# A change to a kernel

A Trainium2 kernel in raw Bass. Each change is traced through the code before it is run; then its result is given, and at the end why.

## The inputs

From the reference program:

~~~python
kernel_name = 'mk_early_fusion_d1_tok_img768_r4_a2e494'
~~~

The reference program's inputs, by name, type and shape:

~~~text
x: float32 [64, 1, 96, 96]
txt: float32 [64, 128, 192]
L0_tok_W: float32 [192, 256]
L0_attn_ln_g: float32 [192]
L0_attn_ln_b: float32 [192]
L0_attn_W_qkv: float32 [192, 576]
L0_attn_b_qkv: float32 [576]
L0_attn_qn_g: float32 [16]
L0_attn_qn_b: float32 [16]
L0_attn_kn_g: float32 [16]
L0_attn_kn_b: float32 [16]
L0_attn_W_proj: float32 [192, 192]
L0_attn_b_proj: float32 [192]
L0_ffn_gumbel_weights: float32 [3]
L0_ffn_n1l_g: float32 [192]
L0_ffn_n1l_b: float32 [192]
L0_ffn_n1s_g: float32 [192]
L0_ffn_n1s_b: float32 [192]
L0_ffn_w_qkv: float32 [192, 576]
L0_ffn_w_proj: float32 [192, 192]
L0_ffn_b_proj: float32 [192]
L0_ffn_n2l_g: float32 [192]
L0_ffn_n2l_b: float32 [192]
L0_ffn_n2s_g: float32 [192]
L0_ffn_n2s_b: float32 [192]
L0_ffn_w_fc1: float32 [192, 768]
L0_ffn_b_fc1: float32 [768]
L0_ffn_w_fc2: float32 [768, 192]
L0_ffn_b_fc2: float32 [192]
~~~

## The kernel

This version passes the check below. Parts that the changes do not touch are left out, as marked.

~~~python
from contextlib import ExitStack
import concourse.bass as bass
from concourse import mybir
F32 = mybir.dt.float32
F16 = mybir.dt.float16
ALU = mybir.AluOpType
ACT = mybir.ActivationFunctionType
AX_X = mybir.AxisListType.X
BATCH = 64
IMG = 36
TXT = 128
SEQ = IMG + TXT
D = 192
H = 12
HD = D // H
PK = 256
HID = 4 * D
EPS = 1e-5
PAIRS = BATCH // 2
LARGE = PAIRS // 2
KEEP = (D, D // 2, D // 3)
P = 128
C = 3
IMG_AT = (0, 64)
IMG_END = 64 + IMG
KT = D // 2
LO = D - P
BLK = 64
NPT = H // 2
HG = 3
NHG = H // HG
TILES = C * NHG
WS = 64.0
SCALE = HD ** -0.5
LOW_ROW = 32
NHT = HID // P
def heads_of(g):
    h = 2 * HG * (g // 2) + g % 2
    return slice(h, h + 2 * HG - 1, 2)
def at(n, per, k):
    if isinstance(n, int):
        return n * per + k
    j, off = n
    return j * (2 * per) + (off * per + k)
def later(n, k):
    return not isinstance(n, int) or n >= k
def build(nc, a):
    ctx = ExitStack()
    with ctx:
        def sb(name, shape, dt=F32):
            return ctx.enter_context(nc.sbuf_tensor(name, shape, dt))
        def sem(name):
            return ctx.enter_context(nc.semaphore(name))
        def sems(name):
            return [sem(f"{name}{i}") for i in range(2)]
        h1_dram = nc.dram_tensor("h1_scratch", [PAIRS, P, C * D], F32, kind="Internal").ap()
        x2_dram = nc.dram_tensor("x2_scratch", [PAIRS, P, C * D], F32, kind="Internal").ap()
        bank = [ctx.enter_context(nc.psum_tensor(f"bank{i}", [P, 512], F32)) for i in range(8)]
        SM = [bank[0], bank[1]]
        SE = [bank[2], bank[3]]
        TP = [bank[4], bank[5]]
        G0, G1 = bank[6], bank[7]
        QK_BANK = (G0, G1, G0)
        V_BANK = ((G1, 0), (G1, D), (G0, 0))
        O_BANK = (SE[0], SE[1], SE[0])
        Y_BANK = ((SE[1], 0), (SE[1], D), (SE[0], 0))
        def half(b):
            return b[:, :].bitcast(F16)
        def item(b):
            return half(TP[b])[:, 0:NPT * SEQ].rearrange("p (t s) -> p t s", t=NPT)
        idf = sb("idf", [P, P])
        idh = sb("idh", [P, P], F16)
# ... lines 73 to 107 left out
        ks = sb("ks", [P, C * H, BLK], F16)
        qT = [sb(f"qT{i}", [P, NPT, 2 * SEQ], F16) for i in range(2)]
        kT = [sb(f"kT{i}", [P, NPT, 2 * SEQ], F16) for i in range(2)]
        v1 = [sb(f"v1_{i}", [P, C, H, 32]) for i in range(2)]
        negmax = sb("negmax", [P, C, H])
        probs = sb("probs", [P, C, H, SEQ])
        oT = sb("oT", [P, 3, C, P])
        rden = sb("rden", [P, C, H])
# ... lines 116 to 149 left out
        s_qhi, s_khi, s_qlo, s_klo, s_mz = sem("q_hi"), sem("k_hi"), sem("q_lo"), sem("k_lo"), sem("shift_cleared")
        s_ktpe, s_kt, s_qtpe, s_qt = sem("k_transposed"), sem("kT_ready"), sem("q_transposed"), sem("qT_ready")
        s_sc, s_mx = sem("scores_for_max"), sem("max_taken")
        s_mh, s_ml = sem("max_hi"), sem("max_lo")
        s_qmpe, s_qm = sem("shifted_q_transposed"), sem("shifted_qT_ready")
# ... lines 155 to 167 left out
        UNITS = 2 * PAIRS
        def kind(n):
            if not 0 <= n < UNITS:
                return None
            return "A" if n < PAIRS else "L" if n < PAIRS + LARGE else "S"
        def run_steps(eng, step):
            n = -2
            while n <= UNITS:
                kinds = [kind(n + i) for i in (-1, 0, 1, 2)]
                end = n
                while [kind(end + i) for i in (-1, 0, 1, 2)] == kinds:
                    end += 1
                pairs = (end - n) // 2
                if n < 2 or n % 2 or pairs < 2:
                    step(n, n % 2, *kinds)
                    n += 1
                else:
                    with eng.Fori(n // 2, n // 2 + pairs) as j:
                        for u in range(2):
                            step((j, u), u, *kinds)
                    n += 2 * pairs
        def plus(n, k):
            return n + k if isinstance(n, int) else (n[0], n[1] + k)
        def pair_of(n, k):
            base = 0 if k == "A" else PAIRS
            return n - base if isinstance(n, int) else n[0] * 2 + (n[1] - base)
        def run_mlp(eng, mstep):
            for lo, hi, k in ((0, LARGE, "L"), (LARGE, PAIRS, "S")):
                n = lo
                for _ in range(2):
                    mstep(n, n % 2, k, k)
                    n += 1
                with eng.Fori(n // 2, (hi - 2) // 2) as j:
                    for u in range(2):
                        mstep((j, u), u, k, k)
                mstep(hi - 2, 0, k, k)
                mstep(hi - 1, 1, k, "S" if hi < PAIRS else None)
        def at_parity(n, per):
            return per * (n // 2 + 1) if isinstance(n, int) else n[0] * per + per * (n[1] // 2 + 1)
        def hin_count(n):
            return 16 * (n // 2 + 1 - PAIRS // 2) if isinstance(n, int) else \
                n[0] * 16 + 16 * (n[1] // 2 + 1 - PAIRS // 2)
        def resx_count(n):
            return at(n, C, C - C * PAIRS)
        def mlp_at(m, k, per, c):
            return at(m, per, c) if k == "L" else at(m, 3 * per, c - 2 * per * LARGE)
        def branch_parity(m, k, br):
            off = m if isinstance(m, int) else m[1]
            return (off if k == "L" else off + br) % 2
        @block.sync
        def _(sp):
            n_w = 0
            def load(dst, src):
                sp.dma_start(dst, src).then_inc(s_w, 16)
            def load_rows(dst, src):
                load(dst[:, 0, :], src[0:P, :])
                load(dst[0:LO, 1, :], src[P:D, :])
                load(dst[LO:P, 1, :], src[P:D, :])
# ... lines 226 to 245 left out
            def index(p):
                return p if isinstance(p, int) else sp.snap(p)
# ... lines 248 to 260 left out
            def store_unit(n, u, k):
                p = index(pair_of(n, k))
                sp.wait_ge(s_y, at(n, C, C))
                dst = h1_dram if k == "A" else x2_dram
                sp.dma_start(dst[bass.ds(p, 1), :, :].rearrange("o p f -> p (o f)"),
                             outb[u][:, :, :].rearrange("p c d -> p (c d)")).then_inc(s_stored[u], 16)
            def step(n, u, ko, kb, kf, kp):
                if kp:
                    load_unit(plus(n, 2), u, kp)
                if ko:
                    store_unit(plus(n, -1), 1 - u, ko)
            sp.wait_ge(s_zero, 1)
            run_steps(sp, step)
            for u in range(2):
                sp.wait_ge(s_stored[u], 16 * PAIRS)
            def mload(m, u):
                p = index(m if isinstance(m, int) else m[0] * 2 + m[1])
                for dst, src, s in ((x2in, x2_dram, s_mx2), (h1in, h1_dram, s_mh1)):
                    sp.dma_start(dst[u][:, :, :].rearrange("p c d -> p (c d)"),
                                 src[bass.ds(p, 1), :, :].rearrange("o p f -> p (o f)")).then_inc(s[u], 16)
            def mstep(m, u, kb, kf):
                if kf:
                    mload(plus(m, 1), 1 - u)
                p = index(m if isinstance(m, int) else m[0] * 2 + m[1])
                sp.wait_ge(m_y, at(m, 3, 3))
                both = a["out"].rearrange("(q b) s d -> q b s d", b=2)[bass.ds(p, 1), :, :, :]\
                    .rearrange("q b s d -> (q b) s d")
                sp.dma_start(both[:, IMG:SEQ, :].rearrange("b t d -> t b d"), outb[u][:, 0:2, :])\
                    .then_inc(s_out[u], 16)
                for b in range(2):
                    sp.dma_start(both[b:b + 1, 0:IMG, :].rearrange("b t d -> t (b d)"),
                                 outb[u][IMG_AT[b]:IMG_AT[b] + IMG, 2, :]).then_inc(s_out[u], 16)
# ... lines 293 to 297 left out
        def _(pool):
# ... lines 299 to 322 left out
            def power(n):
                pool.wait_ge(s_ve, at(n, 2, 2))
                nc.gpsimd.tensor_tensor(rstd[:, :, :], ve[:, :, :],
                                        neghalf[:, 0:2 * C].rearrange("p (a c) -> p a c", a=2),
                                        ALU.pow).then_inc(s_rstd, 1)
            def residual(n, u, k):
                pool.wait_ge(s_xn, at(n, C, C))
                if k == "A":
                    pool.wait_ge(s_tokin[u], at_parity(n, 32))
                    pool.wait_ge(s_toksb, at(n, 1, 1))
                else:
                    pool.wait_ge(s_resx, resx_count(n))
                if later(n, 2):
                    pool.wait_ge(s_y, at(plus(n, -2), C, C))
                nc.gpsimd.tensor_tensor(resb[u][:, :, :], (hin if k == "A" else resx)[u][:, :, :],
                                        b_prj[k][:, :].unsqueeze(1).to_broadcast([P, C, D]),
                                        ALU.add).then_inc(s_resb, 1)
            def gain(n, k):
                if k != "A":
                    return
                pool.wait_ge(s_sq, at(n, 1, 1))
                nc.gpsimd.tensor_tensor(qk[:, :, :, :], qk[:, :, :, :],
                                        gains[:, :, :].unsqueeze(2).to_broadcast([P, 2, C, D]),
                                        ALU.mult).then_inc(s_qkg, 1)
            def lows(n, src, dst, s_hi, s_lo):
                pool.wait_ge(s_hi, at(n, 1, 1))
                nc.gpsimd.tensor_tensor(dst[:, :, D:2 * P], src[:, :, P:D], dst[:, :, P:D],
                                        ALU.subtract).then_inc(s_lo, 1)
                nc.gpsimd.tensor_tensor(dst[:, :, 2 * P:3 * P], src[:, :, 0:P], dst[:, :, 0:P],
                                        ALU.subtract).then_inc(s_lo, 1)
            def clear_shift(n):
                if later(n, 1):
                    pool.wait_ge(s_qmpe, at(plus(n, -1), 2, 2))
                zero = zeros[:, 0:1].unsqueeze(2).to_broadcast([P, C * H, 2])
                nc.gpsimd.tensor_tensor(qs[:, :, 2 * HD:2 * HD + 2], zero, zero, ALU.add).then_inc(s_mz, 1)
            def step(n, u, ko, kb, kf, kp):
                if kf:
                    gain(plus(n, 1), kf)
                if ko:
                    lows(plus(n, -1), on, os_, s_ohi, s_olo)
                if kf:
                    residual(plus(n, 1), 1 - u, kf)
                    clear_shift(plus(n, 1))
                if kp:
                    power(plus(n, 2))
                    lows(plus(n, 2), xn, xs, s_xhi, s_xlo)
            pool.wait_ge(s_wv, SETUP_STEPS)
            run_steps(pool, step)
            def mfront(m, u):
                pool.wait_ge(m_ve, at(m, 1, 1))
                nc.gpsimd.tensor_tensor(rstd[:, 0, :], ve[:, 0, :], neghalf[:, 0:C], ALU.pow).then_inc(m_rstd, 1)
            def mres(m, u, k):
                for s in (s_mx2, s_mh1):
                    pool.wait_ge(s[u], at_parity(m, 16))
                if later(m, 2):
                    pool.wait_ge(m_y, at(plus(m, -2), 3, 3))
                nc.gpsimd.tensor_tensor(resb[u][:, :, :], x2in[u][:, :, :], h1in[u][:, :, :],
                                        ALU.add).then_inc(m_r1, 1)
                pool.wait_ge(m_r1, at(m, 1, 1))
                nc.gpsimd.tensor_tensor(resb[u][:, :, :], resb[u][:, :, :],
                                        b_fc2[k][:, :].unsqueeze(1).to_broadcast([P, C, D]),
                                        ALU.add).then_inc(m_res, 1)
            def mstep(m, u, kb, kf):
                if kf:
                    mfront(plus(m, 1), 1 - u)
                mres(m, u, kb)
            mfront(0, 0)
            run_mlp(pool, mstep)
        @block.scalar
        def _(act):
            def tok_copy(n, u, k):
                if k != "A":
                    return
                act.wait_ge(s_tokmm, at(n, 1, 1))
                if later(n, 2):
                    act.wait_ge(s_xn, at(plus(n, -2), C, C))
                    act.wait_ge(s_resb, at(plus(n, -2), 1, 1))
                nc.scalar.activation(hin[u][0:IMG_END, 2, :], G1[0:IMG_END, 0:D], ACT.Copy).then_inc(s_toksb, 1)
            def x_high(n):
                act.wait_ge(s_xn, at(n, C, C))
                if later(n, 1):
                    act.wait_ge(s_xtpe, at(plus(n, -1), 2, 2))
                nc.scalar.activation(xs[:, :, 0:D], xn[:, :, :], ACT.Copy).then_inc(s_xhi, 1)
            def rows_copy(n, dst, s_pe, s_done, i):
                c0, cn = ((0, 2), (2, 1))[i]
                if dst is xt and i == 0 and later(n, 1):
                    act.wait_ge(s_vmm, at(plus(n, -1), 2, 2))
                act.wait_ge(s_pe, at(n, 2, i + 1))
                nc.scalar.activation(dst[:, c0:c0 + cn, :, :].rearrange("p c t n -> p (c t n)"),
                                     half(TP[i])[:, 0:3 * cn * P], ACT.Copy).then_inc(s_done, 1)
            def qk_copy(n, c):
                act.wait_ge(s_qkmm, at(n, C, c + 1))
                if c == 0 and later(n, 1):
                    act.wait_ge(s_qlo, at(plus(n, -1), 1, 1))
                nc.scalar.activation(qk[:, :, c, :],
                                     QK_BANK[c][:, 0:2 * D].rearrange("p (a d) -> p a d", a=2),
                                     ACT.Copy, scale=1.0 / WS).then_inc(s_qk, 1)
            def v_copy(n, u, chunks):
                c0, cn = chunks[0], len(chunks)
                bk, o = V_BANK[c0]
                act.wait_ge(s_vmm, at(n, 2, 1 if c0 < 2 else 2))
                if c0 == 0 and later(n, 2):
                    act.wait_ge(s_otpe, at(plus(n, -2), 2, 2))
                nc.scalar.activation(v1[u][:, c0:c0 + cn, :, 0:HD],
                                     bk[:, o:o + cn * D].rearrange("p (c h d) -> p c h d", c=cn, h=H),
                                     ACT.Copy, scale=1.0 / WS).then_inc(s_v, 1)
            def qk_square(n, k):
                if k != "A":
                    return
                act.wait_ge(s_qk, at(n, C, C))
                nc.scalar.activation(sq[:, :, :, :], qk[:, :, :, :], ACT.Square).then_inc(s_sq, 1)
            def head_power(n, k):
                if k != "A":
                    return
                act.wait_ge(s_hve, at(n, 1, 1))
                nc.scalar.activation(hrstd[:, :], hvar[:, :], ACT.Ln).then_inc(s_hln, 1)
                act.wait_ge(s_hln, at(n, 1, 1))
                nc.scalar.activation(hrstd[:, :], hrstd[:, :], ACT.Exp, scale=-0.5).then_inc(s_hrstd, 1)
            def k_high(n, k):
                if k == "A":
                    act.wait_ge(s_qkb, at(n, 1, 1))
                else:
                    act.wait_ge(s_qk, at(n, C, C))
                if later(n, 1):
                    act.wait_ge(s_ktpe, at(plus(n, -1), 2, 2))
                src = qk[:, 1, :, :].rearrange("p c (h d) -> p (c h) d", h=H).unsqueeze(2)
                nc.scalar.activation(ks[:, :, 0:2 * HD].rearrange("p g (r d) -> p g r d", r=2),
                                     src.to_broadcast([P, C * H, 2, HD]), ACT.Copy).then_inc(s_khi, 1)
            def q_high(n):
                if later(n, 1):
                    act.wait_ge(s_qmpe, at(plus(n, -1), 2, 2))
                src = qk[:, 0, :, :].rearrange("p c (h d) -> p (c h) d", h=H).unsqueeze(2)
                dst = qs[:, :, :].rearrange("p g (r d) -> p g r d", d=HD)[:, :, 0:4:3, :]
                nc.scalar.activation(dst, src.to_broadcast([P, C * H, 2, HD]), ACT.Copy,
                                     scale=SCALE).then_inc(s_qhi, 1)
            def heads_copy(n, dst, s_pe, s_done):
                act.wait_ge(s_pe, at(n, 2, 2))
                nc.scalar.activation(dst[:, :, SEQ:2 * SEQ], item(1), ACT.Copy).then_inc(s_done, 1)
            def exps(n, tiles):
                for t in tiles:
                    c, g = divmod(t, NHG)
                    rows = P if c < 2 else IMG_END
                    act.wait_ge(s_st, at(n, TILES, t + 1))
                    if t == 0 and later(n, 1):
                        act.wait_ge(s_otpe, at(plus(n, -1), 2, 2))
                    nc.scalar.activation(probs[0:rows, c, heads_of(g), :],
                                         SE[t % 2][0:rows, 0:HG * SEQ].rearrange("p (h s) -> p h s", h=HG),
                                         ACT.Exp).then_inc(s_ex, 1)
            def o_copy(n):
                for b in range(2):
                    act.wait_ge(s_otpe, at(n, 2, b + 1))
                    if b == 0 and later(n, 1):
                        act.wait_ge(s_onpe, at(plus(n, -1), C, C))
                    o = SM[b][:, 0:3 * SEQ].rearrange("p (g s) -> p g s", g=3)
                    nc.scalar.activation(oT[:, :, b, :], o[:, :, 0:TXT], ACT.Copy).then_inc(s_ot, 1)
                    nc.scalar.activation(oT[:, :, 2, IMG_AT[b]:IMG_AT[b] + IMG], o[:, :, TXT:SEQ],
                                         ACT.Copy).then_inc(s_ot, 1)
            def o_high(n):
                act.wait_ge(s_on, at(n, C, C))
                if later(n, 1):
                    act.wait_ge(s_oupe, at(plus(n, -1), 2, 2))
                nc.scalar.activation(os_[:, :, 0:D], on[:, :, :], ACT.Copy).then_inc(s_ohi, 1)
            def step(n, u, ko, kb, kf, kp):
                prev, nx, n2, v = plus(n, -1), plus(n, 1), plus(n, 2), 1 - u
                if kf:
                    qk_copy(nx, 0)
                    qk_copy(nx, 1)
                    qk_copy(nx, 2)
                    qk_square(nx, kf)
                if kp:
                    tok_copy(n2, u, kp)
                if ko:
                    o_high(prev)
                if kf:
                    head_power(nx, kf)
                if ko:
                    rows_copy(prev, ou, s_oupe, s_ou, 0)
                    rows_copy(prev, ou, s_oupe, s_ou, 1)
                if kf:
                    v_copy(nx, v, (0, 1))
                    v_copy(nx, v, (2,))
                if kb:
                    heads_copy(n, qT[u], s_qmpe, s_qm)
                if kf:
                    k_high(nx, kf)
                if kb:
                    exps(n, range(0, 6))
                if kf:
                    q_high(nx)
                if kb:
                    exps(n, range(6, 8))
                if kf:
                    heads_copy(nx, kT[v], s_ktpe, s_kt)
                if kb:
                    exps(n, range(8, 10))
                if kp:
                    x_high(n2)
                if kb:
                    exps(n, range(10, TILES))
                if kf:
                    heads_copy(nx, qT[v], s_qtpe, s_qt)
                if kb:
                    o_copy(n)
                if kp:
                    rows_copy(n2, xt, s_xtpe, s_xt, 0)
                    rows_copy(n2, xt, s_xtpe, s_xt, 1)
            act.wait_ge(s_wv, SETUP_STEPS)
            run_steps(act, step)
            def mfront(m, u):
                act.wait_ge(m_xn, at(m, C, C))
                if later(m, 1):
                    act.wait_ge(m_tpe, at(plus(m, -1), 2, 2))
                nc.scalar.activation(xs[:, :, 0:D], xn[:, :, :], ACT.Copy).then_inc(m_hi, 1)
            def gelus(m, k, branch, row):
                for t in range(NHT):
                    act.wait_ge(m_f1, mlp_at(m, k, NHT, NHT * branch + t + 1))
                    if t == 0:
                        if later(m, 1) or branch >= 2:
                            act.wait_ge(m_f2, mlp_at(m, k, 3, 3 * (branch - 1)))
                    nc.scalar.activation(gT[branch_parity(m, k, branch)][:, t, :],
                                         bank[t % 3][:, 0:C * P], ACT.Gelu,
                                         bias=b_fc1[:, row, t:t + 1], scale=1.0 / WS).then_inc(m_g, 1)
            def mstep(m, u, kb, kf):
                for br, row in enumerate((0,) if kb == "L" else (1, 2, 3)):
                    gelus(m, kb, br, row)
                    if br == 0 and kf:
                        mfront(plus(m, 1), 1 - u)
            mfront(0, 0)
            run_mlp(act, mstep)
        @block.vector
        def _(dve):
            steps = [0]
            def link(ins):
                ins.then_inc(s_wv, 1)
                steps[0] += 1
                dve.wait_ge(s_wv, steps[0])
            V = nc.vector
            link(V.memset(both_rows[:, :], 0.0))
# ... lines 561 to 564 left out
            def split(dst, raw):
                link(V.tensor_copy(dst[:, 0, :], raw[:, 0, :]))
                link(V.tensor_copy(dst[:, 2, :], raw[:, 1, :]))
                link(V.tensor_tensor(dst[:, 1, :], raw[:, 0, :], dst[:, 0, :], ALU.subtract))
                link(V.memset(dst[LO:P, 3, :], 0.0))
                link(V.tensor_tensor(dst[0:LO, 3, :], raw[0:LO, 1, :], dst[0:LO, 2, :], ALU.subtract))
            def center(t, lanes):
                v = t.rearrange("p (g d) -> p g d", d=HD)
                link(V.tensor_reduce(out=gmean[:, lanes, :], in_=v, op=ALU.add, axis=AX_X))
                link(V.tensor_scalar(gmean[:, lanes, :], gmean[:, lanes, :], 1.0 / HD, None, ALU.mult))
                link(V.tensor_tensor(v, v, gmean[:, lanes, :].unsqueeze(2).to_broadcast([P, 24, HD]),
                                     ALU.subtract))
# ... lines 577 to 636 left out
            def norm_stats(n, h, s_st, s_ag, s_v, lanes):
                for c in range(C):
                    V.bn_stats(out=stats[:, c, :], in_=h[:, c, :]).then_inc(s_st, 1)
                dve.wait_ge(s_st, at(n, C, C))
                V.memset(carrier[:, :], 0.0)
                for c in range(C):
                    V.bn_aggr(out=mv[:, c, :], in_=stats[:, c, :]).then_inc(s_ag, 1)
                dve.wait_ge(s_ag, at(n, C, C))
                for lane, (mul, add) in enumerate(lanes):
                    V.tensor_scalar(ve[:, lane, :], mv[:, :, 1], mul, add, ALU.mult, ALU.add).then_inc(s_v, 1)
            def lows(n, src, dst, s_hi, s_lo):
                dve.wait_ge(s_hi, at(n, 1, 1))
                V.tensor_tensor(dst[:, :, D:2 * P], src[:, :, P:D], dst[:, :, P:D],
                                ALU.subtract).then_inc(s_lo, 1)
                V.tensor_tensor(dst[:, :, 2 * P:3 * P], src[:, :, 0:P], dst[:, :, 0:P],
                                ALU.subtract).then_inc(s_lo, 1)
            def x_stats(n, u, k):
                if k == "A":
                    dve.wait_ge(s_tokin[u], at_parity(n, 32))
                    dve.wait_ge(s_toksb, at(n, 1, 1))
                else:
                    dve.wait_ge(s_hin[u], hin_count(n))
                norm_stats(n, hin[u], s_stats, s_aggr, s_ve, ((1.0 + EPS, EPS * EPS), (1.0, EPS)))
# ... lines 660 to 672 left out
            def head_variance(n, k):
                if k != "A":
                    return
                dve.wait_ge(s_sq, at(n, 1, 1))
                V.tensor_reduce(out=hvar[:, :], in_=sq[:, :, :, :].rearrange("p a c (h d) -> p (a c h) d", h=H),
                                op=ALU.add, axis=AX_X).then_inc(s_hvar, 1)
                dve.wait_ge(s_hvar, at(n, 1, 1))
                V.tensor_scalar(hvar[:, :], hvar[:, :], 1.0 / HD, EPS, ALU.mult, ALU.add).then_inc(s_hve, 1)
            def head_norm(n, k):
                if k != "A":
                    return
                heads = qk[:, :, :, :].rearrange("p a c (h d) -> p (a c h) d", h=H)
                dve.wait_ge(s_hrstd, at(n, 1, 1))
                V.scalar_tensor_tensor(out=newton[:, :], in0=hrstd[:, :], scalar=-0.5, in1=hrstd[:, :],
                                       op0=ALU.mult, op1=ALU.mult).then_inc(s_newton, 1)
                dve.wait_ge(s_newton, at(n, 3, 1))
                V.tensor_tensor(newton[:, :], newton[:, :], hvar[:, :], ALU.mult).then_inc(s_newton, 1)
                dve.wait_ge(s_newton, at(n, 3, 2))
                V.scalar_tensor_tensor(out=hrstd[:, :], in0=newton[:, :], scalar=1.5, in1=hrstd[:, :],
                                       op0=ALU.add, op1=ALU.mult).then_inc(s_newton, 1)
                dve.wait_ge(s_newton, at(n, 3, 3))
                dve.wait_ge(s_qkg, at(n, 1, 1))
                V.tensor_tensor(heads, heads, hrstd[:, :].unsqueeze(2).to_broadcast([P, 72, HD]),
                                ALU.mult).then_inc(s_qkn, 1)
                dve.wait_ge(s_qkn, at(n, 1, 1))
                V.tensor_tensor(qk[:, :, :, :], qk[:, :, :, :],
                                shifts[:, :, :].unsqueeze(2).to_broadcast([P, 2, C, D]),
                                ALU.add).then_inc(s_qkb, 1)
            def k_low(n):
                dve.wait_ge(s_khi, at(n, 1, 1))
                V.tensor_tensor(ks[:, :, 3 * HD:4 * HD],
                                qk[:, 1, :, :].rearrange("p c (h d) -> p (c h) d", h=H), ks[:, :, 0:HD],
                                ALU.subtract).then_inc(s_klo, 1)
            def q_low(n):
                dve.wait_ge(s_qhi, at(n, 1, 1))
                V.scalar_tensor_tensor(out=qs[:, :, HD:2 * HD],
                                       in0=qk[:, 0, :, :].rearrange("p c (h d) -> p (c h) d", h=H),
                                       scalar=SCALE, in1=qs[:, :, 0:HD], op0=ALU.mult,
                                       op1=ALU.subtract).then_inc(s_qlo, 1)
            def heads_copy(n, dst, s_pe, s_done):
                dve.wait_ge(s_pe, at(n, 2, 1))
                V.tensor_copy(dst[:, :, 0:SEQ], item(0)).then_inc(s_done, 1)
            def maxes(n, tiles):
                for t in tiles:
                    c, g = divmod(t, NHG)
                    rows = P if c < 2 else IMG_END
                    dve.wait_ge(s_sc, at(n, TILES, t + 1))
                    V.tensor_reduce(out=negmax[0:rows, c, heads_of(g)],
                                    in_=SM[t % 2][0:rows, 0:HG * SEQ].rearrange("p (h s) -> p h s", h=HG),
                                    op=ALU.max, axis=AX_X, negate=True).then_inc(s_mx, 1)
            def shift(n):
                dve.wait_ge(s_mx, at(n, TILES, TILES))
                nm = negmax[:, :, :].rearrange("p c h -> p (c h)")
                V.tensor_copy(qs[:, :, 2 * HD], nm).then_inc(s_mh, 1)
                dve.wait_ge(s_mh, at(n, 1, 1))
                V.tensor_tensor(qs[:, :, 2 * HD + 1], nm, qs[:, :, 2 * HD], ALU.subtract).then_inc(s_ml, 1)
            def o_norm(n, c):
                o = O_BANK[c][:, 0:3 * P].rearrange("p (h e) -> p h e", h=H)
                dve.wait_ge(s_onpe, at(n, C, c + 1))
                V.reciprocal(rden[:, c, :], o[:, :, HD]).then_inc(s_rden, 1)
                dve.wait_ge(s_rden, at(n, C, c + 1))
                if c == 0 and later(n, 1):
                    dve.wait_ge(s_ohi, at(plus(n, -1), 1, 1))
                V.tensor_tensor(on[:, c, :].rearrange("p (h d) -> p h d", h=H), o[:, :, 0:HD],
                                rden[:, c, :].unsqueeze(2).to_broadcast([P, H, HD]),
                                ALU.mult).then_inc(s_on, 1)
            def adds(n, u):
                dve.wait_ge(s_resb, at(n, 1, 1))
                if later(n, 2):
                    dve.wait_ge(s_stored[u], at_parity(plus(n, -2), 16))
                for c in range(C):
                    bk, o = Y_BANK[c]
                    dve.wait_ge(s_ype, at(n, 2, 1 if c < 2 else 2))
                    V.scalar_tensor_tensor(out=outb[u][:, c, :], in0=bk[:, o:o + D], scalar=1.0 / WS,
                                           in1=resb[u][:, c, :], op0=ALU.mult, op1=ALU.add).then_inc(s_y, 1)
            def step(n, u, ko, kb, kf, kp):
                prev, nx, n2, v = plus(n, -1), plus(n, 1), plus(n, 2), 1 - u
                if kb:
                    maxes(n, (0, 1))
                if ko:
                    o_norm(prev, 0)
                    o_norm(prev, 1)
                if kb:
                    maxes(n, (2, 3))
                if ko:
                    o_norm(prev, 2)
                if kb:
                    maxes(n, (4, 5))
                if kf:
                    head_variance(nx, kf)
                if kb:
                    maxes(n, (6, 7))
                    maxes(n, (8, 9))
                if kf:
                    head_norm(nx, kf)
                if kb:
                    maxes(n, (10, 11))
                    shift(n)
                if ko:
                    adds(prev, v)
                if kb:
                    heads_copy(n, qT[u], s_qmpe, s_qm)
                if kp:
                    x_stats(n2, u, kp)
                if kf:
                    k_low(nx)
                if kp:
                    x_norm(n2, u, kp)
                if kf:
                    q_low(nx)
                    heads_copy(nx, kT[v], s_ktpe, s_kt)
                if kf:
                    heads_copy(nx, qT[v], s_qtpe, s_qt)
            dve.wait_ge(s_zero, 1)
            run_steps(dve, step)
            def mfront(m, u):
                dve.wait_ge(s_mx2[u], at_parity(m, 16))
                norm_stats(m, x2in[u], m_stats, m_aggr, m_ve, ((1.0, EPS),))
                dve.wait_ge(m_rstd, at(m, 1, 1))
                if later(m, 1):
                    dve.wait_ge(m_hi, at(plus(m, -1), 1, 1))
                for c in range(C):
                    V.tensor_scalar(xn[:, c, :], x2in[u][:, c, :], mv[:, c, 0:1], rstd[:, 0, c:c + 1],
                                    ALU.subtract, ALU.mult).then_inc(m_xn, 1)
                dve.wait_ge(m_xn, at(m, C, C))
                lows(m, xn, xs, m_hi, m_lo)
            def mT_copy(m, u):
                for i, (c0, cn) in enumerate(((0, 2), (2, 1))):
                    dve.wait_ge(m_tpe, at(m, 2, i + 1))
                    V.tensor_copy(mT[:, :, :].rearrange("p t (c n) -> p c t n", c=C)[:, c0:c0 + cn, :, :],
                                  half(TP[i])[:, 0:cn * 3 * P].rearrange("p (c t n) -> p c t n", c=cn, t=3))\
                        .then_inc(m_t, 1)
            def madds(m, u, k):
                dve.wait_ge(m_res, at(m, 1, 1))
                if later(m, 2):
                    dve.wait_ge(s_out[u], at_parity(plus(m, -2), 48))
                for c in range(C):
                    dve.wait_ge(m_f2, mlp_at(m, k, C, C * (0 if k == "L" else 2) + c + 1))
                    V.tensor_tensor(outb[u][:, c, :], yacc[c][:, 0:D], resb[u][:, c, :],
                                    ALU.add).then_inc(m_y, 1)
            yacc = (bank[3], G0, G1)
            def mstep(m, u, kb, kf):
                if kf:
                    mfront(plus(m, 1), 1 - u)
                    mT_copy(plus(m, 1), 1 - u)
                madds(m, u, kb)
            mfront(0, 0)
            mT_copy(0, 0)
            run_mlp(dve, mstep)
        @block.tensor
        def _(pe):
# ... lines 824 to 845 left out
            def split_product(out, lhs, w, cols, bias=None):
                if bias is not None:
                    mm(out, both_rows[:, :], bias[:, cols], start=True, stop=False)
                for i, (t, slot) in enumerate(((0, 0), (0, 1), (2, 0), (1, 2), (1, 3))):
                    last = mm(out, lhs[:, t, :], w[:, slot, cols], start=i == 0 and bias is None, stop=i == 4)
                return last
            def transposes_rows(src, s_inc, before):
                for i, chunks in enumerate(((0, 1), (2,))):
                    before(i)
                    for m, c in enumerate(chunks):
                        for t in range(3):
                            last = tr(half(TP[i])[:, (3 * m + t) * P:(3 * m + t + 1) * P],
                                      src[:, c, t * P:(t + 1) * P], idh[:, :])
                    last.then_inc(s_inc, 1)
            def transposes_heads(src, s_inc, before):
                for b in range(2):
                    before(b)
                    r = IMG_AT[b]
                    for t in range(NPT):
                        tr(half(TP[b])[:, t * SEQ:t * SEQ + TXT],
                           src[:, H * b + 2 * t:H * b + 2 * t + 2, :].rearrange("p a k -> p (a k)"), idh[:, :])
                    for t in range(NPT):
                        last = tr(half(TP[b])[:, t * SEQ + TXT:(t + 1) * SEQ],
                                  src[r:r + IMG, 2 * H + 2 * t:2 * H + 2 * t + 2, :]
                                  .rearrange("p a k -> p (a k)"), idh[r:r + IMG, r:r + IMG])
                    last.then_inc(s_inc, 1)
            def tok(n, u, k):
                if k != "A":
                    return
                pe.wait_ge(s_tokin[u], at_parity(n, 32))
                if later(n, 1):
                    pe.wait_ge(s_qk, at(plus(n, -1), C, 2))
                for t in range(2):
                    last = mm(G1[0:IMG_END, 0:D], patches[u][:, t, :], tokw[:, t, :], start=t == 0, stop=t == 1)
                last.then_inc(s_tokmm, 1)
            def x_transposes(n):
                pe.wait_ge(s_xlo, at(n, 2, 2))
                def before(i):
                    if later(n, 1):
                        pe.wait_ge(s_qt, at(plus(n, -1), 2, 2))
                transposes_rows(xs, s_xtpe, before)
            def qk_product(n, k, c):
                if c == 0:
                    pe.wait_ge(s_xt, at(n, 2, 2))
                    if later(n, 1):
                        pe.wait_ge(s_v, at(plus(n, -1), 2, 2))
                elif c == 2:
                    pe.wait_ge(s_qk, at(n, C, 1))
                split_product(QK_BANK[c][:, 0:2 * D], xt[:, c, :, :], w_qkv[k],
                              slice(0, 2 * D), b_row[k]).then_inc(s_qkmm, 1)
            def v_product(n, k, chunks, kp):
                pe.wait_ge(s_qk, at(n, C, 2 if chunks[0] == 0 else 3))
                if kp == "A" and chunks[0] == 0:
                    pe.wait_ge(s_toksb, at(plus(n, 1), 1, 1))
                for c in chunks:
                    bk, o = V_BANK[c]
                    last = split_product(bk[:, o:o + D], xt[:, c, :, :], w_qkv[k], slice(2 * D, 3 * D),
                                         b_row[k])
                last.then_inc(s_vmm, 1)
            def k_transposes(n):
                pe.wait_ge(s_klo, at(n, 1, 1))
                def before(b):
                    if later(n, 1):
                        pe.wait_ge(s_qm, at(plus(n, -1), 2, 2))
                    else:
                        pe.wait_ge(s_xt, at(n, 2, 2))
                transposes_heads(ks, s_ktpe, before)
            def q_transposes(n):
                pe.wait_ge(s_qlo, at(n, 1, 1))
                pe.wait_ge(s_mz, at(n, 1, 1))
                def before(b):
                    pe.wait_ge(s_kt, at(n, 2, 2))
                transposes_heads(qs, s_qtpe, before)
            def scores(n, u, tiles, bank_of, keys_out, s_free, s_done):
                lhs, rhs = (kT[u], qT[u]) if keys_out else (qT[u], kT[u])
                for t in tiles:
                    c, g = divmod(t, NHG)
                    if t >= 2:
                        pe.wait_ge(s_free, at(n, TILES, t - 1))
                    for i in range(HG):
                        h = heads_of(g).start + 2 * i
                        r = BLK * (h % 2)
                        cols = slice(i * SEQ, (i + 1) * SEQ)
                        for b in ((c,) if c < 2 else (0, 1)):
                            o = SEQ * b + (0 if c < 2 else TXT)
                            m = TXT if c < 2 else BLK if b == 0 else IMG
                            if c == 2 and i == 0 and b == 0:
                                m = IMG_END
                            q = 0 if c < 2 else IMG_AT[b]
                            last = mm(bank_of[t % 2][q:q + m, cols], lhs[r:r + BLK, h // 2, o:o + m],
                                      rhs[r:r + BLK, h // 2, SEQ * b:SEQ * (b + 1)], start=True, stop=True)
                    last.then_inc(s_done, 1)
            def max_scores(n, u, tiles):
                if tiles[0] == 0:
                    pe.wait_ge(s_kt, at(n, 2, 2))
                    pe.wait_ge(s_qt, at(n, 2, 2))
                    if later(n, 1):
                        pe.wait_ge(s_ot, at(plus(n, -1), 4, 4))
                scores(n, u, tiles, SM, False, s_mx, s_sc)
            def exp_scores(n, u, tiles):
                if tiles[0] == 0:
                    if later(n, 1):
                        pe.wait_ge(s_y, at(plus(n, -1), C, C))
                    pe.wait_ge(s_qm, at(n, 2, 2))
                scores(n, u, tiles, SE, True, s_ex, s_st)
            def shift(n, ko, kf):
                pe.wait_ge(s_ml, at(n, 1, 1))
                def before(b):
                    if ko:
                        pe.wait_ge(s_ou, at(plus(n, -1), 2, 2))
                    else:
                        pe.wait_ge(s_xt, at(plus(n, 1), 2, 2))
                transposes_heads(qs, s_qmpe, before)
            def pv_text(n, u, b, groups):
                for g in groups:
                    for h in range(4 * g, 4 * g + 4):
                        q = 32 * (h % 4)
                        mm(SM[b][q:q + 32, g * SEQ:(g + 1) * SEQ], v1[u][:, b, h, :], probs[:, b, h, :],
                           start=g == 0, stop=False, tile_position=(0, q), skip_group_check=True)
            def pv_first(n, u, b):
                pe.wait_ge(s_ex, at(n, TILES, NHG * (b + 1)))
                if b == 0:
                    pe.wait_ge(s_v, at(n, 2, 2))
                pv_text(n, u, b, (0, 1, 2) if b == 0 else (0, 1))
            def pv_rest(n, u):
                pe.wait_ge(s_ex, at(n, TILES, TILES))
                pv_text(n, u, 1, (2,))
                for b in range(2):
                    r = IMG_AT[b]
                    for h in range(H):
                        g, q = h // 4, 32 * (h % 4)
                        last = mm(SM[b][q:q + 32, g * SEQ:(g + 1) * SEQ], v1[u][r:r + IMG, 2, h, :],
                                  probs[r:r + IMG, 2, h, :], start=False, stop=g == 2, tile_position=(r, q),
                                  skip_group_check=True)
                    last.then_inc(s_otpe, 1)
            def o_transposes(n, c):
                if c == 0:
                    pe.wait_ge(s_ot, at(n, 4, 4))
                elif c == 2:
                    pe.wait_ge(s_on, at(n, C, 1))
                for g in range(3):
                    last = tr(O_BANK[c][:, g * P:(g + 1) * P], oT[:, g, c, :], idf[:, :])
                last.then_inc(s_onpe, 1)
            def ou_transposes(n, kf):
                pe.wait_ge(s_olo, at(n, 2, 2))
                def before(i):
                    if kf:
                        pe.wait_ge(s_xt, at(plus(n, 2), 2, 2))
                transposes_rows(os_, s_oupe, before)
            def proj(n, k):
                pe.wait_ge(s_ou, at(n, 2, 2))
                pe.wait_ge(s_on, at(n, C, C))
                for c in range(C):
                    bk, o = Y_BANK[c]
                    last = split_product(bk[:, o:o + D], ou[:, c, :, :], w_prj[k], slice(0, D))
                    if c:
                        last.then_inc(s_ype, 1)
            def step(n, u, ko, kb, kf, kp):
                prev, nx, n2 = plus(n, -1), plus(n, 1), plus(n, 2)
                if kb:
                    max_scores(n, u, (0, 1))
                if kf:
                    qk_product(nx, kf, 0)
                    qk_product(nx, kf, 1)
                if ko:
                    o_transposes(prev, 0)
                    o_transposes(prev, 1)
                if kf:
                    qk_product(nx, kf, 2)
                if kb:
                    max_scores(n, u, (2, 3))
                if ko:
                    o_transposes(prev, 2)
                if kb:
                    max_scores(n, u, (4, 5))
                if kp:
                    tok(n2, u, kp)
                if kb:
                    max_scores(n, u, (6, 7))
                if ko:
                    ou_transposes(prev, kf)
                if kb:
                    max_scores(n, u, (8, 9))
                if ko:
                    proj(prev, ko)
                if kb:
                    max_scores(n, u, (10, 11))
                if kf:
                    v_product(nx, kf, (0, 1), kp)
                if kb:
                    shift(n, ko, kf)
                if kf:
                    v_product(nx, kf, (2,), kp)
                if kb:
                    exp_scores(n, u, range(0, 6))
                    pv_first(n, u, 0)
                    exp_scores(n, u, range(6, 8))
                if kf:
                    k_transposes(nx)
                if kb:
                    exp_scores(n, u, range(8, 10))
                    pv_first(n, u, 1)
                    exp_scores(n, u, range(10, TILES))
                if kf:
                    q_transposes(nx)
                if kb:
                    pv_rest(n, u)
                if kp:
                    x_transposes(n2)
            pe.wait_ge(s_zero, 1)
            run_steps(pe, step)
            yacc = (bank[3], G0, G1)
            def mT_transposes(m):
                pe.wait_ge(m_lo, at(m, 2, 2))
                def before(i):
                    if later(m, 1):
                        pe.wait_ge(m_t, at(plus(m, -1), 2, 2))
                transposes_rows(xs, m_tpe, before)
            def fc1(m, k, br):
                rows = D if k == "L" else KEEP[br]
                for t in range(NHT):
                    if later(m, 1) or br or t >= 3:
                        pe.wait_ge(m_g, mlp_at(m, k, NHT, NHT * br + t - 2))
                    o = bank[t % 3][:, 0:C * P]
                    cols = slice(t * P, (t + 1) * P)
                    if rows == D:
                        passes = ((0, 0), (1, 0), (0, 2), (2, 1), (3, 1))
                        r = P
                    else:
                        passes = ((0, 0), (1, 0), (0, 2))
                        r = rows
                    for i, (slot, xtile) in enumerate(passes):
                        last = mm(o, w_fc1[k][0:r, slot, cols], mT[0:r, xtile, :], start=i == 0,
                                  stop=i == len(passes) - 1)
                    last.then_inc(m_f1, 1)
            def fc2(m, k, br, n_br):
                w = w_fc2[0 if k == "L" else br + 1]
                ch = D if k == "L" else KEEP[br]
                g = gT[branch_parity(m, k, br)]
                pe.wait_ge(m_g, mlp_at(m, k, NHT, NHT * (br + 1)))
                for c in range(C):
# ... lines 1087 to 1089 left out
                    for t in range(NHT):
                        last = mm(yacc[c][:, 0:ch], g[:, t, c * P:(c + 1) * P], w[:, t, :],
                                  start=br == 0 and t == 0, stop=br == n_br - 1 and t == NHT - 1,
                                  skip_group_check=True)
                    last.then_inc(m_f2, 1)
            def mstep(m, u, kb, kf):
                n_br = 1 if kb == "L" else 3
                fc1(m, kb, 0)
                for br in range(1, n_br):
                    fc1(m, kb, br)
                    fc2(m, kb, br - 1, n_br)
                if kf:
                    mT_transposes(plus(m, 1))
                fc2(m, kb, n_br - 1, n_br)
                if kf:
                    pe.wait_ge(m_t, at(plus(m, 1), 2, 2))
# ... lines 1106 to 1108 left out
NORMS = ("attn_ln_g", "attn_ln_b", "ffn_n1l_g", "ffn_n1l_b", "ffn_n1s_g", "ffn_n1s_b",
         "ffn_n2l_g", "ffn_n2l_b", "ffn_n2s_g", "ffn_n2s_b")
SETUP_LOADS = 1 + 5 * 3 + 1 + 3 * len(NORMS) + 6 + 4
AFTER_QKV = 3 + 23 + 14 + 4
SETUP_STEPS = 104
def kernel(x, txt, L0_tok_W, L0_attn_ln_g, L0_attn_ln_b, L0_attn_W_qkv, L0_attn_b_qkv, L0_attn_qn_g,
# ... lines 1115 to 1137 left out
    a = {k: nc.dram_tensor(f"in_{k}", v.shape, mybir.dt.from_np(v.dtype), kind="ExternalInput").ap()
         for k, v in arrays.items()}
    a["out"] = nc.dram_tensor("out_0", (BATCH, SEQ, D), F32, kind="ExternalOutput").ap()
# ... lines 1141 to 1144 left out
~~~

## The check

Each version is built for the chip and then run in the instruction-level simulator with its race detector on. The run must end, and the outputs must be finite and agree with the reference within bounds. A version can fail by a data race, a semaphore race, a deadlock, NaN or inf, wrong values, a read of memory that it has not written, or a refusal by the build. The simulator fills memory that was never written with NaN and refuses most reads of bytes that still belong to an earlier tile. The race detector takes semaphore waits and drains, with what follows from them, as order. Queue order serves between TensorE's matmuls and transposes, except in the row-tile case below; on another engine it does not order a compute instruction's write after an earlier compute instruction's read, whatever the distance. It also counts as data races, when nothing orders them, two engines on one PSUM bank and 32-partition quadrant, reads included; two matmuls from different row tiles of one tiling mode into one bank and quadrant; and two Pool instructions in which different Q7 cores both read or both write the same 16 partitions, the cores being counted from each operand's start partition. A wait on an engine's compute instruction covers its earlier compute instructions. Most reads of SBUF or PSUM bytes last written under another tensor's name are refused, padding included.

## Change 1, to the kernel above

~~~diff
--- before.py
+++ after.py
@@ -356,11 +356,10 @@
                 zero = zeros[:, 0:1].unsqueeze(2).to_broadcast([P, C * H, 2])
                 nc.gpsimd.tensor_tensor(qs[:, :, 2 * HD:2 * HD + 2], zero, zero, ALU.add).then_inc(s_mz, 1)
             def step(n, u, ko, kb, kf, kp):
-                if kf:
-                    gain(plus(n, 1), kf)
                 if ko:
                     lows(plus(n, -1), on, os_, s_ohi, s_olo)
                 if kf:
+                    gain(plus(n, 1), kf)
                     residual(plus(n, 1), 1 - u, kf)
                     clear_shift(plus(n, 1))
                 if kp:
@@ -487,41 +486,36 @@
                 if kf:
                     qk_copy(nx, 0)
                     qk_copy(nx, 1)
+                if ko:
+                    o_high(prev)
+                if kf:
                     qk_copy(nx, 2)
                     qk_square(nx, kf)
                 if kp:
                     tok_copy(n2, u, kp)
                 if ko:
-                    o_high(prev)
-                if kf:
-                    head_power(nx, kf)
-                if ko:
                     rows_copy(prev, ou, s_oupe, s_ou, 0)
                     rows_copy(prev, ou, s_oupe, s_ou, 1)
                 if kf:
+                    head_power(nx, kf)
+                if kb:
+                    heads_copy(n, qT[u], s_qmpe, s_qm)
+                    exps(n, range(0, 4))
+                if kf:
                     v_copy(nx, v, (0, 1))
+                    k_high(nx, kf)
+                if kb:
+                    exps(n, range(4, 6))
+                if kf:
                     v_copy(nx, v, (2,))
-                if kb:
-                    heads_copy(n, qT[u], s_qmpe, s_qm)
-                if kf:
-                    k_high(nx, kf)
-                if kb:
-                    exps(n, range(0, 6))
-                if kf:
                     q_high(nx)
                 if kb:
                     exps(n, range(6, 8))
-                if kf:
-                    heads_copy(nx, kT[v], s_ktpe, s_kt)
-                if kb:
                     exps(n, range(8, 10))
                 if kp:
                     x_high(n2)
                 if kb:
                     exps(n, range(10, TILES))
-                if kf:
-                    heads_copy(nx, qT[v], s_qtpe, s_qt)
-                if kb:
                     o_copy(n)
                 if kp:
                     rows_copy(n2, xt, s_xtpe, s_xt, 0)
@@ -712,6 +706,9 @@
             def heads_copy(n, dst, s_pe, s_done):
                 dve.wait_ge(s_pe, at(n, 2, 1))
                 V.tensor_copy(dst[:, :, 0:SEQ], item(0)).then_inc(s_done, 1)
+            def heads_copy_1(n, dst, s_pe, s_done):
+                dve.wait_ge(s_pe, at(n, 2, 2))
+                V.tensor_copy(dst[:, :, SEQ:2 * SEQ], item(1)).then_inc(s_done, 1)
             def maxes(n, tiles):
                 for t in tiles:
                     c, g = divmod(t, NHG)
@@ -758,20 +755,19 @@
                     o_norm(prev, 2)
                 if kb:
                     maxes(n, (4, 5))
+                    maxes(n, (6, 7))
                 if kf:
                     head_variance(nx, kf)
                 if kb:
-                    maxes(n, (6, 7))
                     maxes(n, (8, 9))
-                if kf:
-                    head_norm(nx, kf)
-                if kb:
                     maxes(n, (10, 11))
                     shift(n)
                 if ko:
                     adds(prev, v)
                 if kb:
                     heads_copy(n, qT[u], s_qmpe, s_qm)
+                if kf:
+                    head_norm(nx, kf)
                 if kp:
                     x_stats(n2, u, kp)
                 if kf:
@@ -781,8 +777,9 @@
                 if kf:
                     q_low(nx)
                     heads_copy(nx, kT[v], s_ktpe, s_kt)
-                if kf:
+                    heads_copy_1(nx, kT[v], s_ktpe, s_kt)
                     heads_copy(nx, qT[v], s_qtpe, s_qt)
+                    heads_copy_1(nx, qT[v], s_qtpe, s_qt)
             dve.wait_ge(s_zero, 1)
             run_steps(dve, step)
             def mfront(m, u):
@@ -962,11 +959,11 @@
                         q = 32 * (h % 4)
                         mm(SM[b][q:q + 32, g * SEQ:(g + 1) * SEQ], v1[u][:, b, h, :], probs[:, b, h, :],
                            start=g == 0, stop=False, tile_position=(0, q), skip_group_check=True)
-            def pv_first(n, u, b):
+            def pv_first(n, u, b, groups):
                 pe.wait_ge(s_ex, at(n, TILES, NHG * (b + 1)))
-                if b == 0:
+                if b == 0 and groups[0] == 0:
                     pe.wait_ge(s_v, at(n, 2, 2))
-                pv_text(n, u, b, (0, 1, 2) if b == 0 else (0, 1))
+                pv_text(n, u, b, groups)
             def pv_rest(n, u):
                 pe.wait_ge(s_ex, at(n, TILES, TILES))
                 pv_text(n, u, 1, (2,))
@@ -1004,47 +1001,51 @@
                 prev, nx, n2 = plus(n, -1), plus(n, 1), plus(n, 2)
                 if kb:
                     max_scores(n, u, (0, 1))
-                if kf:
-                    qk_product(nx, kf, 0)
-                    qk_product(nx, kf, 1)
                 if ko:
                     o_transposes(prev, 0)
                     o_transposes(prev, 1)
                 if kf:
-                    qk_product(nx, kf, 2)
+                    qk_product(nx, kf, 0)
                 if kb:
                     max_scores(n, u, (2, 3))
                 if ko:
                     o_transposes(prev, 2)
+                if kf:
+                    qk_product(nx, kf, 1)
                 if kb:
                     max_scores(n, u, (4, 5))
+                if kf:
+                    qk_product(nx, kf, 2)
+                if kb:
+                    max_scores(n, u, (6, 7))
                 if kp:
                     tok(n2, u, kp)
                 if kb:
-                    max_scores(n, u, (6, 7))
+                    max_scores(n, u, (8, 9))
                 if ko:
                     ou_transposes(prev, kf)
                 if kb:
-                    max_scores(n, u, (8, 9))
+                    max_scores(n, u, (10, 11))
                 if ko:
                     proj(prev, ko)
                 if kb:
-                    max_scores(n, u, (10, 11))
+                    shift(n, ko, kf)
+                    exp_scores(n, u, range(0, 2))
                 if kf:
                     v_product(nx, kf, (0, 1), kp)
                 if kb:
-                    shift(n, ko, kf)
+                    exp_scores(n, u, range(2, 4))
                 if kf:
                     v_product(nx, kf, (2,), kp)
                 if kb:
-                    exp_scores(n, u, range(0, 6))
-                    pv_first(n, u, 0)
+                    exp_scores(n, u, range(4, 6))
+                    pv_first(n, u, 0, (0, 1, 2))
                     exp_scores(n, u, range(6, 8))
                 if kf:
                     k_transposes(nx)
                 if kb:
                     exp_scores(n, u, range(8, 10))
-                    pv_first(n, u, 1)
+                    pv_first(n, u, 1, (0, 1))
                     exp_scores(n, u, range(10, TILES))
                 if kf:
                     q_transposes(nx)
~~~

### Trace

1. Hunks in order.
 - Pool `step`: `gain(nx)` moves behind `lows(prev, on, os_)`; touches `qk`, `os_`, s_sq, s_qkg, s_ohi, s_olo.
 - ACT `step`: `o_high(prev)` moves between `qk_copy` 1 and 2; `head_power` goes behind the `ou` row copies; `exps` 0..3 precede `v_copy` (0,1); `v_copy` (2,) follows exps 4..5; the copies of TP[1] into `kT[v]` and `qT[v]` leave ACT.
 - DVE: new `heads_copy_1` reads `item(1)` and writes columns SEQ:2*SEQ, incrementing s_kt or s_qt; `maxes` (6,7) precedes `head_variance`; `head_norm` follows the shifted-q copy.
 - PE: `pv_first` takes groups; the qk, o-transpose, tok, ou, proj, v and exp pieces are reordered.

2. Pool: can `lows` in front of `gain` block? `lows(prev)` waits s_ohi, from `o_high`, which waits `act.wait_ge(s_on, at(n, C, C))`. `o_norm(prev, 2)` needs `maxes` (2,3) and PE `o_transposes(prev, 2)`, whose wait is s_on count 1. None needs `gain`. `head_norm` alone waits s_qkg, and it lies after `adds(prev)` on DVE. `residual(nx)` still waits s_y(prev), which `adds` gives before `head_norm`. The Pool order is consistent.

3. ACT start against PE. `qk_copy(nx, 1)` precedes `o_high`, and PE issues `qk_product` 1 after `o_transposes` 2. That needs only s_on 1, from DVE `o_norm` 0 after maxes 0,1. `qk_product` 2 comes after max 4,5 and waits s_qk count 1. No cycle. G0 is free for product 0 by `pe.wait_ge(s_v, at(plus(n, -1), 2, 2))`; G1 is covered by the same wait, and the token data in G1 was copied before `v_product(n)` through s_toksb. For unit 0, s_xt follows x_stats, which waits s_toksb.

4. `head_variance(nx)` on DVE needs s_sq from `qk_square`, after `qk_copy` 2. PE issues product 2 before max 6,7, but product 2 waits only s_qk count 1, from `qk_copy` 0, so DVE's earlier `maxes` cannot be stuck on it. ACT's `head_power` stands after `rows_copy(prev, ou)`, which needs `ou_transposes` behind max 8,9. DVE must pass `head_variance` to serve those, and s_sq comes earlier on ACT than the row copies. Order closes. WAR on `sq`: ACT waited s_hve of the earlier unit. WAR on `hrstd`: s_hve(nx) follows `head_norm(n)` on DVE.

5. Middle of the step. PE: proj, `shift`, exp 0..1, v (0,1), exp 2..3, v (2,), exp 4..5. `shift` waits s_ml and s_ou(prev); DVE issues `shift` and `adds(prev)` before the qT copy; ACT has rows_copy and head_power behind it. `exp_scores` waits s_y(prev) and s_qm count 2, from DVE's `heads_copy` (before `head_norm`) and ACT's `heads_copy`. Exp tiles 2 and 3 wait s_ex 1 and 2. PE's v (0,1) in between waits only s_qk 2 and s_toksb, both ahead on ACT. ACT then runs `v_copy` (0,1) with s_vmm 1, already issued, and `k_high`, which waits s_qkb from `head_norm`; that needs s_qkg and s_hrstd, both earlier. Exp 4..5 wait s_ex 3 and 4, given before `v_copy`. `v_copy` (2,) wants s_vmm 2, issued before exp 4. Nothing circles.

6. Late part. `k_transposes(nx)` stands after exp 6..7 and waits s_klo. DVE `k_low` follows `x_stats(n2)`, with its tokens copied earlier by `tok_copy`, and s_khi precedes exps 4. `q_low` follows `x_norm(n2)` (partly left out), needing s_rstd from `power(n2)`, after `clear_shift(nx)`, which wants s_qmpe(n), already past. `q_high` precedes exps 6. `x_high(n2)` needs `x_norm`, and precedes exps 10..11; PE reaches exp 10 with no wait on later ACT work. `q_transposes` waits s_qlo, s_mz and s_kt 2; DVE supplies s_kt twice after s_ktpe 1 and 2. Then the two qT copies release `x_transposes` and the next `max_scores`.

7. Are s_kt and s_qt still exact? Before, each got one increment from DVE and one from ACT; now two from DVE. All printed waits are for `at(n, 2, 2)`. Unit 0 needs 2, unit 1 needs 4, the last unit 128 needs 256; no wait separates the halves.

8. Does the new DVE writer collide with ACT on `qT`? ACT writes `qT[u][:, :, SEQ:2*SEQ]` after s_qmpe(n). PE's `shift(n)` lies behind max_scores, whose `pe.wait_ge(s_qt, at(n, 2, 2))` covers the DVE write. In the reverse direction, ACT's shifted write of unit n-1 gives s_qm, which exp_scores(n-1) waited for before PE's later s_qtpe(nx) released DVE. PE reads of `kT[v]` and `qT[v]` by unit n-1 precede s_ktpe(nx), since MATMULs complete in program order.

9. TP[1] is now read by DVE. `q_transposes` waits s_kt 2, `x_transposes` waits s_qt of nx 2, and `k_transposes` waits s_qm 2, so PE cannot write it under a read. ACT reads it only after a further PE transpose group, so two readers never meet. The operand is fp16 read from PSUM at the same shape as `item(0)` into SBUF. The Trainium skill's PSUM page allows VectorE PSUM reads at any dtype; only narrow writes are restricted.

10. ACT lost waits on s_ktpe and s_qtpe of nx. `k_high(nx+1)` has its own s_ktpe wait; `q_high(nx+1)` waits s_qmpe(nx), later on PE than s_qtpe(nx). `q_high` reads `qk` on the strength of `k_high`'s wait, earlier on the same queue. `qk_copy` 0 waits s_qlo(n), and `q_low(n)` waited s_qhi, so ACT's own reads are ordered before the overwrite.

11. SE banks: `o_transposes(prev)` writes SE after `pv_rest` waited all 12 exps; proj waits s_on 3; exp_scores waits s_y. SM: `pv_first` comes after `shift`, hence s_ml and all maxes. Its waits are still s_ex 4 and 8 and s_v(n); the groups passed equal the old tuples. Score row tiles: `r = BLK * (h % 2)` follows g parity, as does the bank t%2, so each SM or SE bank sees one row tile of scores.

12. Ends. Step -1 has kf and kp only: `k_transposes(0)` waits s_xt and the chain runs to x_transposes(1). Step 0 has no ko, so `shift` waits s_xt(1). At UNITS-1 there is no kf; max_scores' s_qt wait clears TP for ou_transposes. At UNITS, exp_scores had waited s_qm. From A to L units, `head_power`, `gain` and `head_norm` return together, and `k_high` waits s_qk 3.

13. Forecast: no fault was found on the printed lines; `load_unit` and part of `x_norm` stay unseen. The riskiest new access is DVE's write of the upper half of `qT[v]`, shared with ACT; s_qt in max_scores and s_qm in exp_scores close it. A pass is expected.

Verdict before the run: it passes the check (chance of passing: 88 in 100).

### Result

The version passed the check.

## Why change 1 passed

A near version deadlocked:

~~~text
DeadlockException: Deadlock detected!
simulate(): machine quiescent with 14 timeline(s) still parked — deadlock:
  Core 0: ACT waits for PE, PE waits for PL, PL waits for ACT.
  The program has branches, so an instruction said to be still to come may never run.
  Core 0: ACT is stuck at I-1167 (EventSemaphore, just before kernel.py:399): tok_multiplied (Sem111) is 3 and must be >= 4. PE I-6289 (Matmult, kernel.py:877) would add 1, but comes 12 instructions after I-6275, where PE is stuck; 2 more instructions would add to it.
  Core 0: PE is stuck at I-6275 (EventSemaph
~~~

From that version to this one (the hunks that bear on the fault; 4 others are left out):

~~~diff
--- before.py
+++ after.py
@@ -487,4 +487,7 @@
                     qk_copy(nx, 0)
                     qk_copy(nx, 1)
+                if ko:
+                    o_high(prev)
+                if kf:
                     qk_copy(nx, 2)
                     qk_square(nx, kf)
@@ -492,27 +495,21 @@
                     tok_copy(n2, u, kp)
                 if ko:
-                    o_high(prev)
-                if kf:
-                    head_power(nx, kf)
-                if ko:
                     rows_copy(prev, ou, s_oupe, s_ou, 0)
                     rows_copy(prev, ou, s_oupe, s_ou, 1)
                 if kf:
-                    v_copy(nx, v, (0, 1))
-                    v_copy(nx, v, (2,))
+                    head_power(nx, kf)
                 if kb:
                     heads_copy(n, qT[u], s_qmpe, s_qm)
                     exps(n, range(0, 4))
                 if kf:
+                    v_copy(nx, v, (0, 1))
                     k_high(nx, kf)
                 if kb:
                     exps(n, range(4, 6))
                 if kf:
+                    v_copy(nx, v, (2,))
                     q_high(nx)
                 if kb:
                     exps(n, range(6, 8))
-                if kf:
-                    heads_copy(nx, kT[v], s_ktpe, s_kt)
-                if kb:
                     exps(n, range(8, 10))
                 if kp:
@@ -1020,22 +1019,25 @@
                 if kb:
                     max_scores(n, u, (6, 7))
+                if kp:
+                    tok(n2, u, kp)
+                if kb:
+                    max_scores(n, u, (8, 9))
                 if ko:
                     ou_transposes(prev, kf)
-                if kp:
-                    tok(n2, u, kp)
-                if kb:
-                    max_scores(n, u, (8, 9))
+                if kb:
+                    max_scores(n, u, (10, 11))
                 if ko:
                     proj(prev, ko)
                 if kb:
-                    max_scores(n, u, (10, 11))
+                    shift(n, ko, kf)
+                    exp_scores(n, u, range(0, 2))
                 if kf:
                     v_product(nx, kf, (0, 1), kp)
                 if kb:
-                    shift(n, ko, kf)
+                    exp_scores(n, u, range(2, 4))
                 if kf:
                     v_product(nx, kf, (2,), kp)
                 if kb:
-                    exp_scores(n, u, range(0, 6))
+                    exp_scores(n, u, range(4, 6))
                     pv_first(n, u, 0, (0, 1, 2))
                     exp_scores(n, u, range(6, 8))
~~~

The easiest place to break is the triangle of `tok`, `tok_copy`, `o_high` and `ou_transposes`.

- ACT's `tok_copy(n2, u, kp)` waits `s_tokmm`, from PE's `tok(n2, u, kp)`.
- PE's `ou_transposes(prev, kf)` waits `s_olo`, from Pool's `lows(plus(n, -1), on, os_, s_ohi, s_olo)`.
- Pool's `lows` waits `s_ohi`, from ACT's `o_high(prev)`.

The near version put `tok` behind `ou_transposes` on PE while ACT kept `tok_copy` before `o_high`. That closes ACT→PE→Pool→ACT, the ring in the message. `tok_multiplied` is 3 and must reach 4, which is unit 3, so n = 1: the first step that has `ko`. PE's own wait is cut off in the message; `s_olo` is likely.

Here both edges are turned: `tok` stands after max 6,7 and before `ou_transposes`, and `o_high` stands before `tok_copy`. Either alone would break this ring. `o_high` needs `s_on` count 3, whose `o_transposes(prev, 2)` is ahead of `tok` on PE. `tok` needs `s_qk` count 2, from `qk_copy(nx, 1)`, ahead of `o_high` on ACT. The kernel before the change was protected by `tok` preceding `ou_transposes`.

The deciding rule comes from the code: each queue stops at its waits, and those waits must form no ring. The message confirms it.

On a chip. No chip run of this version is shown, and a pass in the simulator leaves that open.

The trace in hindsight. The forecast was right. Steps 2 to 6, which followed the waits across queues, carried it, but none closed `tok_copy` against `tok` and `ou_transposes`, the ring the near version met.

Step 7 is false: "the last unit 128 needs 256". With UNITS = 2 * 32 = 64, the last unit is 63 and needs 128.

Step 4 is false: "DVE must pass `head_variance` to serve those". PE's max 8 and 9 wait s_mx 7 and 8, which `maxes(n, (6, 7))` completes before `head_variance`.

Step 6 calls `x_norm` "partly left out" and step 13 speaks of "part of `x_norm`", but no line of its body is printed. Step 6 rested partly on that body, and the pass settles that doubt for the simulator.

To carry over. When work is reordered on several queues, take each moved wait and follow it through every queue back to its start, at the first step where all branches are active. Here the order of `tok` and `ou_transposes` on PE must be read together with that of `tok_copy` and `o_high` on ACT.
